# A change to a kernel

A Trainium2 kernel in raw Bass. Each change is traced through the code before it is run; then its result is given, and at the end why.

## The inputs

From the reference program:

~~~python
kernel_name = 'mk_sandwich_d1_jaxref_r4_6669b2'
~~~

The reference program's inputs, by name, type and shape:

~~~text
L0_attn_x: float32 [8, 512, 256]
L0_attn_w_q: float32 [256, 1024]
L0_attn_w_kv: float32 [256, 2048]
L0_attn_w_out: float32 [1024, 256]
L0_attn_b_out: float32 [256]
L0_attn_scale: float32 [1, 16, 1, 1]
L0_ffn_w1_w: float32 [1024, 256]
L0_ffn_w1_s: float32 [1024]
L0_ffn_w2_w: float32 [1024, 256]
L0_ffn_w2_s: float32 [1024]
L0_ffn_h1_w: float32 [1024, 1024]
L0_ffn_h1_s: float32 [1024]
L0_ffn_h2_w: float32 [1024, 1024]
L0_ffn_h2_s: float32 [1024]
L0_ffn_w3_w: float32 [256, 1024]
L0_ffn_w3_s: float32 [256]
~~~

## The kernel

This version passes the check below. Parts that the changes do not touch are left out, as marked.

~~~python
import concourse.bass as bass
from concourse import mybir
from contextlib import ExitStack
import numpy as np
B, S, D, H, DH = 8, 512, 256, 16, 64
HP = H // 2
NT = S // 128
HID = 1024
KH = HID // 128
EPS = 1e-5
TINY = 1e-24
TOP = 80.0
NG = B * H
NP = B * HP
# ... lines 15 to 22 stand in the diff
    def __init__(self, engine, sems):
        self.e, self.sems, self.seen = engine, sems, {}
    def wait_ge(self, name, value):
        if value > self.seen.get(name, 0):
            self.e.wait_ge(self.sems[name], value)
            self.seen[name] = value
class Semaphores(dict):
    def __init__(self, nc, ctx):
        super().__init__()
        self.nc, self.ctx = nc, ctx
    def __missing__(self, name):
        self[name] = self.ctx.enter_context(self.nc.semaphore("s_" + name))
# ... lines 35 to 38 left out
def slot(i):
    g, c = divmod(i, 2)
    return g, c, g // H, i % 8, i < NU
def tiles_of(i):
    todo = {6: [(i // 8 + 2, 0)], 0: [(i // 8 + 1, 1)], 1: [(i // 8 + 1, 2)], 2: [(i // 8 + 1, 3)]}.get(i % 8, [])
    return [NT * Q + t for Q, t in todo if Q < NQ]
def values_of(i):
    Q = i // 8 + 1
    return 2 * Q + i % 8 - 3 if i % 8 in (3, 4) and Q < NQ else None
def pair_of(i):
    n = 2 * (i // 8) + {0: 1, 5: 2}.get(i % 8, NP)
    return n if n < NP else None
def quad_of(i):
    n = (i - 15) // 8
    return n if i % 8 == 7 and 0 <= n < NQ else None
def bank_plan():
    order = [(u, -2) for u in [("x", 0), ("x", 1)] + [("qk", t) for t in range(NT)]]
    order += [(u, -1) for u in [("v", 0), ("Tk", 0), ("Tq", 0), ("v", 1), ("qk", NT)]]
    for i in range(SLOTS):
# ... lines 58 to 67 left out
        if i == NU - 3:
            order += [(("x3", 0), i), (("x3", 1), i)]
        if i in FLAG_AT:
            order.append((("flag", FLAG_AT.index(i)), i))
    order += [(("flag", 2), SLOTS), (("flag", 3), SLOTS)]
    order += [(("x3", n), SLOTS + n) for n in range(2, 2 * B)]
    plan, last, free = {}, {}, {0: -3, 1: -3, 2: -3}
    for n, (user, i) in enumerate(order):
        bank = user[1] % 2 if user[0] == "x3" else 2 if i == SLOTS else min(free, key=free.get)
# ... lines 77 to 80 left out
def wait_bank(q, user):
    bank, before = PLAN[user]
    if before is not None:
# ... lines 84 to 100 left out
        elif kind == "flag":
            q.wait_ge("flag", n + 1)
# ... lines 103 to 109 left out
def free0(q):
    q.wait_ge("v", 4 * 4 * B)
    q.wait_ge("qk", NQ * NT)
def free1(q):
    free0(q)
    q.wait_ge("Tq", NP)
    q.wait_ge("Tk", NP)
def free2(q):
    q.wait_ge("pv", NU)
    q.wait_ge("ph", NU)
    q.wait_ge("pl", NU)
    q.wait_ge("ssum", NQ * NT)
def free3(q):
    q.wait_ge("out", 2 * NQ)
    q.wait_ge("on", 2 * NP)
    q.wait_ge("nl", NP)
def free4(q):
    q.wait_ge("x1r", NT * B)
FIRST = {0: 0, 1: 4, 2: 12, 3: 20}
COUNT = {0: 4, 1: 8, 2: 8, 3: 2}
# ... lines 130 to 141 stand in the diff
    return 24 * b + 8 * n + m + 1
def last_bank(M, b, t):
    if b == B - 1:
        return (M.WB + M.TB)[t][:, 0:256]
    return M.WB[t // 2][:, (t % 2) * 256:(t % 2) * 256 + 256]
def wait_last(q, b, n):
    if n == 0:
        q.wait_ge("w3", NT * b)
    else:
        q.wait_ge("grp", grp(b, n - 1, KH - 1))
def sync_program(q, M):
    e, S = q.e, q.sems
# ... lines 154 to 163 left out
    def stack(n, odd):
        g, own = 2 * n + odd, slice(64 * odd, 64 * odd + 64)
# ... lines 166 to 170 left out
        e.dma_start(to[0:64, :, :], M.turned[own, 1:4, :].bitcast(f32)).then_inc(S[f"k{n % 2}{odd}0"], 16)
        e.dma_start(to[64:128, 0:2, :], M.turned[own, 0:3:2, :].bitcast(f32)).then_inc(S[f"k{n % 2}{odd}1"], 16)
    def take_sums(g):
        n, odd = divmod(g, 2)
        row, to = slice(64 - odd, 65 - odd), slice(64 * odd, 64 * odd + 64)
        q.wait_ge("ev", g + 1)
        q.wait_ge("rp", n - 1)
        e.dma_start(M.Dp[to, n % 2, :], M.Ev[row, g % 4, :].rearrange("p (a b) -> p a b", b=8)
                    ).then_inc(S[f"dp{n % 2}{odd}"], 16)
# ... lines 180 to 182 left out
    def spread_rec(n):
        q.wait_ge(f"rw{n % 2}", 16 * (n // 2 + 1))
        q.wait_ge("on", 2 * (n - 1))
        for odd in range(2):
            row = M.rows[n][64 * odd:64 * odd + 64, :].rearrange("a b -> (a b)").unsqueeze(0)
            e.dma_start(M.Rb[64 * odd:64 * odd + 64, n % 2, :], row.to_broadcast([64, 512])
                        ).then_inc(S[f"rb{n % 2}{odd}"], 16)
    def load_xr(b):
        q.wait_ge("x1", 16 * b)
# ... lines 192 to 194 left out
    def store_x1(b):
        q.wait_ge("x1r", NT * b + NT)
        e.dma_start(M.x1[b], M.xr[:, :, :]).then_inc(S["x1"], 16)
    def load_xv(b):
        if b >= 2:
            q.wait_ge(f"store{b % 2}", 16 * (b // 2))
        q.wait_ge("x1", 16 * (b + 1))
        free0(q)
        e.dma_start(M.xv[:, b % 2, :, :], M.x1[b]).then_inc(S[f"x1{b % 2}"], 16)
# ... lines 204 to 208 left out
    for name, dst, src in M.constants:
        e.dma_start(dst, src).then_inc(S["cst"], 16)
    for odd in (0, 1):
        stack(0, odd)
    for i in range(SLOTS):
        g, c, b, r, live = slot(i)
        i32_, pb = i % 32, i // 32 - 1
        if i in (5, 6):
            load_wo(i - 3)
        if i % 2 == 0 and 0 <= i // 2 - 2 < NG:
            take_sums(i // 2 - 2)
        if i % 4 == 0 and 0 <= i // 4 - 2 < NP:
            spread_rec(i // 4 - 2)
        if pair_of(i) is not None:
            stack(pair_of(i), 0)
        late = 2 if i % 8 == 2 else 1
        if i >= late and i % 8 in (2, 6) and pair_of(i - late) is not None:
            stack(pair_of(i - late), 1)
        if i % 4 == 3 and 0 <= i // 4 - 1 < NP:
            store_rec(i // 4 - 1)
        if i - NU == 10:
            store_x1(B - 1)
        if 0 <= pb < B - 1 and i32_ == 16:
            store_x1(pb)
        if i == 3:
            load_x(1)
        if b + 2 < B and i32_ == 27:
# ... lines 236 to 243 stand in the diff
        load_xv(b)
    for t0, t1 in ((0, NT - 1), (NT - 1, NT)):
        q.wait_ge("x2", NT * (B - 1) + t1)
        e.dma_start(M.out[B - 1][:, t0:t1, :], M.xv[:, (B - 1) % 2, t0:t1, :]).then_inc(S["last"], 16)
def pool_program(q, M):
    e, S = q.e, q.sems
    e.memset(M.ident[:, :], 0.0).then_inc(S["c0"])
    e.memset(M.half[:, :], -0.5).then_inc(S["c0"])
    e.memset(M.ones[:, :], 1.0).then_inc(S["one"])
    for part, value in enumerate((1.0, 0.0)):
        e.memset(M.V[:, :, part, 64:65].bitcast(f32), value).then_inc(S["vc"])
    q.wait_ge("c0", 2)
    e.affine_select(out=M.ident[:, :], in_=M.ident[:, :], compare_op=ALU.not_equal, fill=1.0, base=0,
                    pattern=[[-1, 128]], channel_multiplier=1).then_inc(S["c1"])
# ... lines 258 to 261 left out
    def norm_root(b):
        q.wait_ge("ve", b + 1)
        e.tensor_tensor(M.rd[:, :], M.ve[:, :], M.half[:, 0:NT], ALU.pow).then_inc(S["rd"])
    def head_root(u):
        ss, rs, qd = M.ss[:, u % 2, :], M.rs[:, u % 2, :], (u // NT) % 4
        q.wait_ge("ssum", u + 1)
        e.tensor_scalar_max(ss, ss, TINY).then_inc(S["smax"])
        q.wait_ge("smax", u + 1)
        q.wait_ge("qkn", u - 1)
        e.tensor_tensor(rs, ss, M.half[:, :], ALU.pow).then_inc(S["rs"])
        q.wait_ge("rs", u + 1)
        q.wait_ge("eq", 3)
        e.tensor_tensor(rs, rs, M.eq[:, qd, :, :, :].rearrange("p b c d -> p (b c d)"), ALU.mult).then_inc(S["rq"])
    def o_high(n):
# ... lines 276 to 281 stand in the diff
    def ln1b(b, t):
        q.wait_ge("rd", b + 1)
        e.tensor_scalar(M.xt[:, t, :], M.xt[:, t, :], M.mv[:, t, 0:1], M.rd[:, t:t + 1],
                        ALU.subtract, ALU.mult).then_inc(S["xn"])
    def add_x(b, t):
        q.wait_ge("yn", NT * b + t + 1)
        q.wait_ge("xr", 16 * (b + 1))
        e.tensor_tensor(M.xr[:, t, :], M.xr[:, t, :], M.y[:, t, :], ALU.add).then_inc(S["x1r"])
    def norm_root3(b):
        q.wait_ge("ve3", b + 1)
        e.tensor_tensor(M.rd[:, :], M.ve[:, :], M.half[:, 0:NT], ALU.pow).then_inc(S["rd3"])
# ... lines 293 to 296 left out
        q.wait_ge("ve4", B + t)
        e.tensor_tensor(M.rd2[:, t:t + 1], M.ve2[:, t:t + 1], M.half[:, 0:1], ALU.pow).then_inc(S["rd4"])
    def store(b):
        q.wait_ge("x2", NT * b + NT)
        e.dma_start(M.out[b], M.xv[:, b % 2, :, :]).then_inc(S[f"store{b % 2}"], 16)
    norm_root(0)
    for t in range(NT + 1):
        head_root(t)
    for i in range(SLOTS):
        g, c, b, r, live = slot(i)
        i32_, pb = i % 32, i // 32 - 1
# ... lines 308 to 314 stand in the diff
        if 0 <= pb < B - 1 and i32_ == 12:
            for t in range(NT):
                add_x(pb, t)
        for u in tiles_of(i):
# ... lines 319 to 328 stand in the diff
                if n == 1:
                    if b and m == NT - 1:
                        out_root4(b - 1)
                    elif b and m == KH - 1:
                        store(b - 1)
                if n == 2 and b + 1 < B and m == 2:
                    norm_root3(b + 1)
    for t in range(NT):
        last_root(t)
    q.wait_ge(f"store{B % 2}", 16 * (B // 2))
    q.wait_ge(f"store{(B - 1) % 2}", 16 * (B // 2 - 1))
    q.wait_ge("last", 32)
def act_program(q, M):
    e, S = q.e, q.sems
    e.dma_start(M.bb[:, :], M.bout).then_inc(S["bb"], 16)
    e.dma_start(M.es[:, :], M.scale).then_inc(S["sc"], 16)
    q.wait_ge("sc", 16)
# ... lines 346 to 385 left out
    def evacuate(g):
        q.wait_ge("pv", 2 * g + 2)
        q.wait_ge("on", 2 * (g // 2 - 1))
        q.wait_ge("wl", WPOS[6])
        e.activation(M.Ev[:, g % 4, :], M.OB[:, :], ACT.Copy).then_inc(S["ev"])
    def copy_piece(n):
        raw, src = M.raw[n], M.pieces[n]
        e.dma_start(raw, src).then_inc(S["raw"], 16)
    def load_piece(n):
        layer = layer_of(n)
        if layer < 2:
            free_quad(q, NQ - 4 + n // 3)
        else:
# ... lines 399 to 404 stand in the diff
            q.wait_ge("xT3", 2 * b + k + 1)
            if b:
                q.wait_ge("grp", grp(b - 1, 0, KH - 1))
            free1(q)
            e.activation(M.xh3[:, k, :], M.TB[bank][:, :], ACT.Copy).then_inc(S["xh3"])
    def gate(b, n, m):
        u = m % 2
        q.wait_ge("grp", grp(b, n, m))
        q.wait_ge("cst", 64)
        if n == 0:
            q.wait_ge("ed", 8 * b + m - 1)
            free1(q)
            e.activation(M.gg[:, u, :], M.FB[(2 * m) % 4][:, :], ACT.Silu,
                         scale=M.sc["s1"][:, m:m + 1]).then_inc(S["ea"])
        else:
            q.wait_ge("hl", hcount(b, n, m) - 2)
            e.activation(M.hr[:, u, :], M.FB[m % 4][:, :], ACT.Gelu,
                         scale=M.sc["t1" if n == 1 else "t2"][:, m:m + 1]).then_inc(S["ea"])
    def high0(b, m):
        q.wait_ge("ed", 8 * b + m + 1)
        q.wait_ge("w3", NT * b)
        (free3 if b % 2 else free2)(q)
        e.activation(M.hh[b % 2][:, m, :], M.hr[:, m % 2, :], ACT.Copy).then_inc(S["hh0"])
# ... lines 428 to 441 left out
    for i in range(SLOTS):
# ... lines 443 to 448 left out
            p_high(i)
        if i % 2 and 0 <= i // 2 - 1 < NG:
            evacuate(i // 2 - 1)
        if i < 3:
            split_w(4 + i)
        if i in (5, 6, 12, 13):
            split_wo(i - 5 if i < 7 else i - 10)
        for u in tiles_of(i):
            square(u)
        if values_of(i) is not None:
            v_high(values_of(i))
# ... lines 460 to 469 stand in the diff
            load_piece(LOADS.index(i))
        if i == NU - 3:
# ... lines 472 to 479 stand in the diff
                gate(b, n, m)
                if n == 0 and m == KH - 1:
# ... lines 482 to 490 stand in the diff
        for odd in range(2):
            for part in range(2):
                q.wait_ge(f"k{n % 2}{odd}{part}", 16 * (n // 2 + 1))
def vector_program(q, M):
    e, S = q.e, q.sems
    def scales():
        e.memset(M.eq[:, :, :, :, :].rearrange("p a b c d -> p (a b c d)"), 1.0).then_inc(S["eq"])
        q.wait_ge("es", 1)
        for j in range(2):
            q.wait_ge("eq", 1)
            e.tensor_copy(M.eq[:, :, j, 0, :], M.es[:, :].rearrange("p (a b d) -> p a b d", a=4, b=2)[:, :, j, :]
                          ).then_inc(S["eq"])
        e.tensor_scalar(M.sh[:, :], M.es[:, :], -1.0, TOP, ALU.mult, ALU.add).then_inc(S["sh"])
        q.wait_ge("sh", 1)
        e.tensor_scalar_min(M.sh[:, :], M.sh[:, :], 0.0).then_inc(S["sh"])
    def stats(src, t, st, mv, name, n):
        e.bn_stats(st[:, t, :], src).then_inc(S[name + "a"])
        q.wait_ge(name + "a", n)
        e.bn_aggr(mv[:, t, :], st[:, t, :]).then_inc(S[name + "b"])
    def ln1(b, t):
        q.wait_ge("x", 16 * (b + 1))
        q.wait_ge("xn", NT * b)
        stats(M.xt[:, t, :], t, M.st, M.mv, "ln1", NT * b + t + 1)
        if t == NT - 1:
            q.wait_ge("ln1b", NT * b + NT)
            e.tensor_scalar_add(M.ve[:, :], M.mv[:, :, 1], EPS).then_inc(S["ve"])
    def ln1b(b, t):
        q.wait_ge("rd", b + 1)
        e.tensor_scalar(M.xt[:, t, :], M.xt[:, t, :], M.mv[:, t, 0:1], M.rd[:, t:t + 1],
                        ALU.subtract, ALU.mult).then_inc(S["xn"])
    def x_low(b, k):
# ... lines 522 to 524 left out
        e.tensor_tensor(M.xl[:, k, :], M.G[bank][:, :], M.xh[:, k, :].bitcast(f32), ALU.subtract).then_inc(S["xl"])
    def split_w(n):
        qd, k = divmod(n, 2)
        q.wait_ge("wh", WPOS[n])
        e.tensor_tensor(M.wl[:, qd, k, :], M.stage[n], M.wh[:, qd, k, :].bitcast(f32),
                        ALU.subtract).then_inc(S["wl"])
    def split_wo(k):
        o = slice(2 * k, 2 * k + 2)
        q.wait_ge("wh", 9 + k)
        e.tensor_tensor(M.ol[:, o, :], M.ostage[k % 2], M.oh[:, o, :].bitcast(f32), ALU.subtract).then_inc(S["wl"])
# ... lines 535 to 538 left out
    def head_scale(u):
# ... lines 540 to 545 left out
        e.tensor_tensor(M.qk[:, Q % 2, t, :].rearrange("p (h d) -> p h d", d=DH),
                        M.G[bank][:, :].rearrange("p (h d) -> p h d", d=DH), r, ALU.mult).then_inc(S["qkn"])
    def v_low(n):
# ... lines 549 to 551 left out
        for src, hi, lo in M.v_move(bank, n):
            e.tensor_tensor(lo, src, hi.bitcast(f32), ALU.subtract).then_inc(S["vl"])
    def turn_low(n, j):
# ... lines 555 to 558 left out
        e.tensor_tensor(M.turned[:, low, :], M.G[bank][:, :], M.turned[:, high, :].bitcast(f32), ALU.subtract
                        ).then_inc(S["tlk" if j else "tlq"])
    def p_low(u):
        q.wait_ge("ph", u + 1)
        q.wait_ge("pv", u - 2)
        e.tensor_tensor(M.Pl[:, u % 3, :], M.P[:, u % 2, :], M.Ph[:, u % 3, :].bitcast(f32),
                        ALU.subtract).then_inc(S["pl"])
    def invert(n):
        for odd in range(2):
            q.wait_ge(f"dp{n % 2}{odd}", 16 * (n // 2 + 1))
        if n >= 2:
            q.wait_ge(f"rw{n % 2}", 16 * (n // 2))
        e.reciprocal(M.Rp[:, n % 2, :], M.Dp[:, n % 2, :]).then_inc(S["rp"])
    def normal(n):
        q.wait_ge("nl", n - 1)
        for odd in range(2):
            own = slice(64 * odd, 64 * odd + 64)
            q.wait_ge(f"rb{n % 2}{odd}", 16 * (n // 2 + 1))
            q.wait_ge("ev", 2 * n + odd + 1)
            e.tensor_tensor(M.on[own, n % 2, :], M.Ev[own, (2 * n + odd) % 4, :], M.Rb[own, n % 2, :],
                            ALU.mult).then_inc(S["on"])
    def o_low(n):
        q.wait_ge("nh", n + 1)
        q.wait_ge("out", 2 * (n // 2) - 2)
        e.tensor_tensor(M.nl[:, n % 2, :], M.on[:, n % 2, :], M.nh[:, n % 2, :].bitcast(f32),
                        ALU.subtract).then_inc(S["nl"])
    def add_part(Q, half):
        n = 2 * Q + half
        y = M.y[:, 2 * half:2 * half + 2, :]
        q.wait_ge("out", n + 1)
        if Q % 4 == 0:
            q.wait_ge("bb", 16)
            q.wait_ge("wl", WPOS[7])
            q.wait_ge("x1r", NT * (Q // 4))
        q.wait_ge("yb", n - 1)
        e.tensor_tensor(y, M.G[PLAN["y", n][0]][:, :].rearrange("p (a b) -> p a b", a=2),
                        y if Q % 4 else M.bb[:, :].unsqueeze(1).to_broadcast([128, 2, 256]), ALU.add).then_inc(S["yb"])
    def finish(b, t):
        q.wait_ge("yb", 8 * b + 7 + t // 2)
        stats(M.y[:, t, :], t, M.st2, M.mv2, "ln2", NT * b + t + 1)
        if t == NT - 1:
            q.wait_ge("ln2b", NT * b + NT)
            e.tensor_scalar_add(M.ve2[:, :], M.mv2[:, :, 1], EPS).then_inc(S["ve2"])
    def out_scale(b, t):
        q.wait_ge("rd2", b + 1)
        e.tensor_scalar(M.y[:, t, :], M.y[:, t, :], M.mv2[:, t, 0:1], M.rd2[:, t:t + 1],
                        ALU.subtract, ALU.mult).then_inc(S["yn"])
    def finish2(b, t):
        out_scale(b, t)
        q.wait_ge("yn", NT * b + t + 1)
        q.wait_ge("xr", 16 * (b + 1))
        e.tensor_tensor(M.xr[:, t, :], M.xr[:, t, :], M.y[:, t, :], ALU.add).then_inc(S["x1r"])
    def count_piece(n):
        layer = layer_of(n)
        q.wait_ge(f"f{n}", 16)
        q.wait_ge("cnt", n)
        words = M.flat_place[n].bitcast(mybir.dt.uint16)
        e.tensor_scalar(M.junk[:, :], words[:, 0:2048:2], 0.0, None, ALU.not_equal, ALU.add,
                        accum_out=M.cnt[:, n:n + 1]).then_inc(S["cnt"])
        if n + 1 == FIRST[layer] + COUNT[layer]:
            q.wait_ge("cnt", n + 1)
            e.reduce_sum(M.tot[:, layer:layer + 1], M.cnt[:, FIRST[layer]:n + 1], AX.X).then_inc(S["tot"])
    def flag(layer):
        q.wait_ge("fsum", layer + 1)
        bank = PLAN["flag", layer][0]
        e.tensor_copy(M.flag[:, layer:layer + 1], M.G[bank][:, 0:1]).then_inc(S["flag"])
        if layer == 3:
            q.wait_ge("flag", 4)
            e.reduce_sum(M.any[:, :], M.flag[:, :], AX.X).then_inc(S["any"])
    def norm3(b, t):
        q.wait_ge(f"x1{b % 2}", 16 * (b // 2 + 1))
        q.wait_ge("xn3", NT * b)
        stats(M.xv[:, b % 2, t, :], t, M.st, M.mv, "ln3", NT * b + t + 1)
        if t == NT - 1:
            q.wait_ge("ln3b", NT * b + NT)
            e.tensor_scalar_add(M.ve[:, :], M.mv[:, :, 1], EPS).then_inc(S["ve3"])
    def norm3b(b, t):
        q.wait_ge("rd3", b + 1)
        q.wait_ge("xT3", 2 * b)
        free1(q)
        e.tensor_scalar(M.xn[:, t, :], M.xv[:, b % 2, t, :], M.mv[:, t, 0:1], M.rd[:, t:t + 1],
                        ALU.subtract, ALU.mult).then_inc(S["xn3"])
    def x3_low(b):
        for k in range(2):
            bank = PLAN["x3", 2 * b + k][0]
            q.wait_ge("xh3", 2 * b + k + 1)
            e.tensor_tensor(M.xl3[:, k, :], M.TB[bank][:, :], M.xh3[:, k, :].bitcast(f32),
                            ALU.subtract).then_inc(S["xl3"])
    def gate(b, m):
        u = m % 2
        q.wait_ge("grp", grp(b, 0, m))
        q.wait_ge("ea", hcount(b, 0, m))
        q.wait_ge("hl", hcount(b, 0, m) - 2)
        e.scalar_tensor_tensor(out=M.hr[:, u, :], in0=M.FB[(2 * m + 1) % 4][:, :], scalar=M.sc["s2"][:, m:m + 1],
                               in1=M.gg[:, u, :], op0=ALU.mult, op1=ALU.mult).then_inc(S["ed"])
    def halves(b, n, m):
        dst = (b + n) % 2
        hi, lo, raw = M.hh[dst][:, m, :], M.hl[dst][:, m, :], M.hr[:, m % 2, :]
        if n == 0:
            q.wait_ge("hh0", 8 * b + m + 1)
        else:
            q.wait_ge("ea", hcount(b, n, m))
            wait_last(q, b, n)
            (free3 if dst else free2)(q)
            e.tensor_copy(hi, raw).then_inc(S["hh"])
            q.wait_ge("hh", 16 * b + 8 * (n - 1) + m + 1)
        wait_last(q, b, n)
        (free3 if dst else free2)(q)
        e.tensor_tensor(lo, raw, hi.bitcast(f32), ALU.subtract).then_inc(S["hl"])
    def finish4(b, t):
        q.wait_ge("w3", NT * b + (t + 1 if b == B - 1 else NT))
        q.wait_ge("s3", 16)
        q.wait_ge("x2", NT * b)
        free4(q)
        e.tensor_tensor(M.yf[:, t, :], last_bank(M, b, t), M.s3b[:, :], ALU.mult).then_inc(S["wy"])
        q.wait_ge("wy", NT * b + t + 1)
        stats(M.yf[:, t, :], t, M.st2, M.mv2, "ln4", NT * b + t + 1)
        if b == B - 1:
            q.wait_ge("ln4b", NT * b + t + 1)
            e.tensor_scalar_add(M.ve2[:, t:t + 1], M.mv2[:, t, 1:2], EPS).then_inc(S["ve4"])
        elif t == NT - 1:
            q.wait_ge("ln4b", NT * b + NT)
            e.tensor_scalar_add(M.ve2[:, :], M.mv2[:, :, 1], EPS).then_inc(S["ve4"])
    def finish4b(b, t):
        q.wait_ge("rd4", b + 1 + (t if b == B - 1 else 0))
        e.tensor_scalar(M.yf[:, t, :], M.yf[:, t, :], M.mv2[:, t, 0:1], M.rd2[:, t:t + 1],
                        ALU.subtract, ALU.mult).then_inc(S["yn4"])
        q.wait_ge("yn4", NT * b + t + 1)
        e.tensor_tensor(M.xv[:, b % 2, t, :], M.xv[:, b % 2, t, :], M.yf[:, t, :], ALU.add).then_inc(S["x2"])
# ... lines 688 to 696 left out
    head_sums(0)
    for t in range(1, NT):
        head_sums(t)
        head_scale(t - 1)
    head_scale(NT - 1)
    v_low(0)
    split_w(2)
    turn_low(0, 1)
    turn_low(0, 0)
    split_w(3)
    v_low(1)
# ... lines 708 to 716 stand in the diff
        if 0 <= i - 1 < NU:
            p_low(i - 1)
        if i < 3:
# ... lines 720 to 728 stand in the diff
                finish(pb, t)
            if i32_ == 12:
                for t in range(NT):
                    out_scale(pb, t)
        if b + 1 < B:
            for t in {3: (0,), 4: (1, 2, 3)}.get(i32_, ()):
                ln1(b + 1, t)
            if i32_ == 21:
                x_low(b + 1, 1)
        for u in tiles_of(i):
            head_sums(u)
        if values_of(i) is not None:
            v_low(values_of(i))
        if pair_of(i) is not None:
            turn_low(pair_of(i), 1)
# ... lines 744 to 782 stand in the diff
                if n == 0:
                    gate(b, m)
                if n or m == KH - 1:
# ... lines 786 to 791 stand in the diff
                if b == 0 and n == 2 and m in (1, 2):
                    count_piece(FIRST[3] + m - 1)
                if b == 0 and n and m == 5:
                    flag(n + 1)
                if n == 1 and b:
                    if m < NT:
                        finish4(b - 1, m)
                    else:
                        finish4b(b - 1, m - NT)
                if n == 2 and b + 1 < B:
                    if m in (1, 2):
                        norm3(b + 1, 2 * m - 2)
                        norm3(b + 1, 2 * m - 1)
                    if m in (4, 5):
                        norm3b(b + 1, 2 * m - 8)
                        norm3b(b + 1, 2 * m - 7)
# ... lines 808 to 814 left out
def tensor_program(q, M):
    e, S = q.e, q.sems
    def x_turn(b, k):
        bank = wait_bank(q, ("x", 2 * b + k))
        q.wait_ge("c1", 1)
        for t in range(NT):
            q.wait_ge("xn", NT * b + t + 1)
            d = e.transpose(M.G[bank][:, t * 128:(t + 1) * 128], M.xt[:, t, k * 128:(k + 1) * 128], M.ident[:, :])
        d.then_inc(S["xT"])
    def project(t, qd, c0, c1, ps):
        xs = slice(t * 128, (t + 1) * 128)
# ... lines 826 to 868 left out
    def values(u):
        g, c = divmod(u, 2)
        Q = g // 4
# ... lines 872 to 876 left out
        q.wait_ge("ev", g)
# ... lines 878 to 884 left out
    def outp(Q, half):
        bank = wait_bank(q, ("y", 2 * Q + half))
        q.wait_ge("nl", 2 * Q + 2)
        q.wait_ge("wh", WO_ALL)
        q.wait_ge("wl", WO_ALL)
        for t in (2 * half, 2 * half + 1):
            ts = slice(t * 128, (t + 1) * 128)
            ps = M.G[bank][:, (t % 2) * 256:(t % 2) * 256 + 256]
            for p in range(2):
                for m, (l, r) in enumerate(((M.nh, M.oh), (M.nl, M.oh), (M.nh, M.ol))):
                    d = e.matmul(ps, l[:, p, ts], r[:, 2 * (Q % 4) + p, :], start=p == 0 and m == 0,
                                 stop=p == 1 and m == 2, skip_group_check=True)
        d.then_inc(S["out"])
    def turn3(b):
        for k in range(2):
            bank = wait_bank(q, ("x3", 2 * b + k))
            q.wait_ge("xn3", NT * b + NT)
            for t in range(NT):
                d = e.transpose(M.TB[bank][:, t * 128:(t + 1) * 128], M.xn[:, t, k * 128:(k + 1) * 128],
                                M.ident[:, :])
            d.then_inc(S["xT3"])
    def wait_group(b, n, m):
# ... lines 907 to 911 left out
        elif n == 0:
            q.wait_ge("exp", NU - 1 + m)
# ... lines 914 to 921 left out
        if m == 0:
            q.wait_ge("flag", n + 1)
            if n == 0:
                q.wait_ge("xl3", 2 * b + 2)
    def flag_sum(layer):
        bank = wait_bank(q, ("flag", layer))
        q.wait_ge("tot", layer + 1)
        q.wait_ge("one", 1)
        e.matmul(M.G[bank][:, 0:1], M.ones[:, :], M.tot[:, layer:layer + 1], start=True, stop=True
                 ).then_inc(S["fsum"])
    def kind(rounded):
        return f32r if rounded else f32
    def group(b, n, m, rounded):
        ms, to = slice(m * 128, (m + 1) * 128), kind(rounded)
        wait_group(b, n, m)
        if n == 0:
            for j, f in enumerate((M.f1, M.f2)):
                ps = M.FB[(2 * m + j) % 4][:, :]
                for k in range(2):
                    w = f[:, k, ms].bitcast(to)
                    e.matmul(ps, w, M.xh3[:, k, :].bitcast(to), start=k == 0, stop=False)
                    d = e.matmul(ps, w, M.xl3[:, k, :].bitcast(to), start=False, stop=k == 1)
                d.then_inc(S["grp"])
            return
        f, src = (M.f3, M.f4)[n - 1], (b + n - 1) % 2
        ps = M.FB[m % 4][:, :]
        for k in range(KH):
            q.wait_ge("hl", hcount(b, n - 1, k))
            w = f[:, k, ms].bitcast(to)
# ... lines 951 to 967 stand in the diff
        for t in range(NT):
            ts = slice(t * 128, (t + 1) * 128)
            ps = last_bank(M, b, t)
            for k in range(KH):
                q.wait_ge("hl", hcount(b, 2, k))
                if t == 0 and k == 0:
                    q.wait_ge("yb", 2 * NQ)
                    q.wait_ge("ev", NG)
                    q.wait_ge("wy", NT * b)
                w = M.f5[:, k, :].bitcast(to)
# ... lines 978 to 993 stand in the diff
                group(b, n, m, rounded)
        if b + 1 < B:
            turn3(b + 1)
        last_tiles(b, rounded)
    def other_batches():
        q.wait_ge("any", 1)
# ... lines 1000 to 1009 stand in the diff
    x_turn(0, 0)
    x_turn(0, 1)
    for t in range(NT):
        qk_tile(t)
    v_tiles(0)
    turn(0, 1)
# ... lines 1016 to 1022 stand in the diff
        if 0 <= i - 2 < NU:
            values(i - 2)
        for u in tiles_of(i):
            qk_tile(u)
        if values_of(i) is not None:
            v_tiles(values_of(i))
        if pair_of(i) is not None:
            turn(pair_of(i), 1)
            turn(pair_of(i), 0)
        if quad_of(i) is not None:
            outp(quad_of(i), 0)
            outp(quad_of(i), 1)
        if b + 1 < B and i % 32 in (19, 20):
# ... lines 1036 to 1051 stand in the diff
        first = 8 * (n // 2 % 2) + 4 * (n % 2)
        hi, lo = (self.V[:, first:first + 4, part, :] for part in range(2))
        src = self.G[bank][:, :].rearrange("p (a b d) -> p a b d", a=4, b=2)
        return [(src[:, :, odd, :], hi[:, :, 65 * odd:65 * odd + 64], lo[:, :, 65 * odd:65 * odd + 64])
                for odd in range(2)]
    def v_operands(self, Q, jt, k):
        at, odd = 8 * (Q % 2) + 2 * jt + k // 2, k % 2
        return self.V[:, at, 0, odd:odd + 128], self.V[:, at, 1, odd:odd + 128]
def attention_memory(M, sb):
    w = sb("w", [128, 4, 2, 2, 768], f32r)
    M.wh, M.wl = w[:, :, 0, :, :], w[:, :, 1, :, :]
    M.xt = sb("xt", [128, NT, 256], f32)
    M.xh = sb("xh", [128, 2, 512], f32r)
    M.xl = sb("xl", [128, 2, 512], f32r)
    M.qk = sb("qk", [128, 2, NT, 512], f32)
    M.sq = sb("sq", [128, 512], f32)
    M.V = sb("V", [128, 2 * NT * 2, 2, 129], f32r)
    M.turned = sb("turned", [128, 4, 512], f32r)
    M.stack = sb("stack", [128, 3, 3, 512], f32r)
    M.P = sb("P", [128, 2, 1024], f32)
    M.Ph = sb("Ph", [128, 3, 1024], f32r)
    M.Pl = sb("Pl", [128, 3, 1024], f32r)
    work = sb("work", [128, 8, 512], f32)
    M.Ev, M.Rb, M.on = work[:, 0:4, :], work[:, 4:6, :], work[:, 6:8, :]
    M.nh = sb("nh", [128, 2, 512], f32r)
    M.nl = sb("nl", [128, 2, 512], f32r)
    M.oh = sb("oh", [128, HP, 256], f32r)
    M.ol = sb("ol", [128, HP, 256], f32r)
    M.y = sb("y", [128, NT, 256], f32)
    M.xr = sb("xr", [128, NT, 256], f32)
    M.bb = sb("bb", [128, 256], f32)
    M.es = sb("es", [128, H], f32)
    M.sh = sb("sh", [128, H], f32)
    M.eq = sb("eq", [128, 4, 2, 2, 2], f32)
    M.ss = sb("ss", [128, 2, 8], f32)
    M.rs = sb("rs", [128, 2, 8], f32)
    M.Dp = sb("Dp", [128, 2, 8], f32)
    M.Rp = sb("Rp", [128, 2, 8], f32)
    flat = work[:, :, :].rearrange("p a b -> p (a b)")
    M.stage = ([M.P[:, i, 0:768] for i in range(2)] + [flat[:, i * 768:(i + 1) * 768] for i in range(5)]
               + [M.y[:, :, :].rearrange("p a b -> p (a b)")[:, 0:768]])
    M.ostage = [M.xr[:, 0:2, :], M.xr[:, 2:4, :]]
def feed_forward_memory(M, sb):
    M.f1 = sb("f1", [128, 2, HID], f32r)
    M.f2 = sb("f2", [128, 2, HID], f32r)
    M.f3 = sb("f3", [128, KH, HID], f32r)
    M.xv = sb("xv", [128, 2, NT, D], f32)
    M.xn = sb("xn", [128, NT, D], f32)
    M.xh3 = sb("xh2", [128, 2, 512], f32r)
    M.xl3 = sb("xl2", [128, 2, 512], f32r)
    M.gg = sb("gg", [128, 2, 512], f32)
    M.hr = sb("hr", [128, 2, 512], f32)
    hh0 = sb("hh0", [128, KH, 512], f32r)
    hl0 = sb("hl0", [128, KH, 512], f32r)
    M.f4 = sb("f4", [128, KH, HID], f32r)
    hh1 = sb("hh1", [128, KH, 512], f32r)
    hl1 = sb("hl1", [128, KH, 512], f32r)
    M.f5 = sb("f5", [128, KH, D], f32r)
    M.yf = sb("yf", [128, NT, D], f32)
    M.s3b = sb("s3b", [128, D], f32)
    M.hh, M.hl = (hh0, hh1), (hl0, hl1)
def build(nc, x, wqkv, wout, bout, scale, w1, w2, h1, h2, w3, s1, s2, t1, t2, s3, out):
    M = Memory()
    M.x, M.wqkv, M.wout, M.bout, M.scale, M.s3, M.out = x, wqkv, wout, bout, scale, s3, out
    M.rows = nc.dram_tensor("rows", (NP, 128, 8), f32, kind="Internal").ap()
    M.x1 = nc.dram_tensor("x1", (B, 128, NT, 256), f32, kind="Internal").ap()
    raw = [nc.dram_tensor(name, s, f32, kind="Internal").ap() for name, s in (
        ("raw1", (128, 2, HID)), ("raw2", (128, 2, HID)), ("raw3", (128, KH, HID)), ("raw4", (128, KH, HID)),
        ("raw5", (128, KH, D)))]
    with ExitStack() as ctx:
        sems = Semaphores(nc, ctx)
        def on(stack):
            return lambda name, shape, dt: stack.enter_context(nc.sbuf_tensor(name, shape, dt))
        M.SB = [ctx.enter_context(nc.psum_tensor(f"pair{i}", [128, 1024], f32)) for i in range(2)]
        M.G = [ctx.enter_context(nc.psum_tensor(f"bank{i}", [128, 512], f32)) for i in range(3)]
        M.OB = ctx.enter_context(nc.psum_tensor("bank3", [128, 512], f32))
        M.FB = [M.SB[i][:, j * 512:j * 512 + 512] for i in range(2) for j in range(2)]
        M.TB, M.WB = M.G[0:2], [M.G[2], M.OB]
        sb = on(ctx)
        M.ident, M.half = sb("ident", [128, 128], f32), sb("half", [128, 8], f32)
        M.cnt, M.tot = sb("cnt", [128, PIECES], f32), sb("tot", [128, 4], f32)
        M.ones, M.junk = sb("ones", [128, 128], f32), sb("junk", [128, 1024], mybir.dt.uint8)
        M.flag, M.any, M.pre = sb("flag", [128, 4], f32), sb("any", [128, 1], f32), sb("pre", [128, 1], f32)
        M.sc = {n: sb("c" + n, [128, KH], f32) for n in ("s1", "s2", "t1", "t2")}
        M.constants = [(n, M.sc[n][:, :], a) for n, a in (("s1", s1), ("s2", s2), ("t1", t1), ("t2", t2))]
        M.st, M.mv = sb("st3", [128, NT, 6], f32), sb("mv3", [128, NT, 2], f32)
        M.ve, M.rd = sb("ve3", [128, NT], f32), sb("rd3", [128, NT], f32)
        M.st2, M.mv2 = sb("st4", [128, NT, 6], f32), sb("mv4", [128, NT, 2], f32)
        M.ve2, M.rd2 = sb("ve4", [128, NT], f32), sb("rd4", [128, NT], f32)
        with ExitStack() as a:
            attention_memory(M, on(a))
        with ExitStack() as a:
            feed_forward_memory(M, on(a))
        M.pieces, M.raw, M.place, M.flat_place = [], [], [], []
        for w, r, f in zip((w1, w2, h1, h2, w3), raw, (M.f1, M.f2, M.f3, M.f4, M.f5)):
            step = 1024 // w.shape[2]
            for k in range(0, w.shape[1], step):
                ks = slice(k, k + step)
# ... lines 1150 to 1169 left out
def kernel(**inputs):
# ... lines 1171 to 1184 left out
    arrays = {
# ... lines 1186 to 1192 left out
        "s1": cols(g["ffn_w1_s"]), "s2": cols(g["ffn_w2_s"]),
# ... lines 1194 to 1204 left out
~~~

## The check

Each version is built for the chip and then run in the instruction-level simulator with its race detector on. The run must end, and the outputs must be finite and agree with the reference within bounds. A version can fail by a data race, a semaphore race, a deadlock, NaN or inf, wrong values, a read of memory that it has not written, or a refusal by the build. The simulator fills memory that was never written with NaN and refuses most reads of bytes that still belong to an earlier tile. The race detector takes semaphore waits and drains, with what follows from them, as order. Queue order serves between TensorE's matmuls and transposes, except in the row-tile case below; on another engine it does not order a compute instruction's write after an earlier compute instruction's read, whatever the distance. It also counts as data races, when nothing orders them, two engines on one PSUM bank and 32-partition quadrant, reads included; two matmuls from different row tiles of one tiling mode into one bank and quadrant; and two Pool instructions in which different Q7 cores both read or both write the same 16 partitions, the cores being counted from each operand's start partition. A wait on an engine's compute instruction covers its earlier compute instructions. Most reads of SBUF or PSUM bytes last written under another tensor's name are refused, padding included.

## Change 1, to the kernel above

~~~diff
--- before.py
+++ after.py
@@ -15,8 +15,8 @@
 NQ = B * 4
 NU = 2 * NG
 SLOTS = NU + 13
-HEAD = NU + 2
 FLAG_AT = (246, 257)
+LATE = NP - 3
 f32, f32r, i32 = mybir.dt.float32, mybir.dt.float32r, mybir.dt.int32
 ALU, ACT, AX = mybir.AluOpType, mybir.ActivationFunctionType, mybir.AxisListType
 class Queue:
@@ -130,12 +130,11 @@
 PIECES = 22
 def layer_of(n):
     return 0 if n < 4 else 1 if n < 12 else 2 if n < 20 else 3
-LOADS = (223, 226, 227, 231, 234, 235, 239, 242, 243, 247, 250, 251) + tuple(NU + 3 + n for n in range(10))
-COUNTS = (228, 230, 231, 238, 243, 244, 246, 247, 248, 252, 253, 254)
+LOADS = (223, 226, 227, 231, 234, 235, 239, 242, 243, 247, 250, 251)
+COUNTS = (228, 230, 231, 235, 238, 239, 242, 246, 247)
 def copy_at(i):
     n, r = divmod(i - 11, 8)
     return n if r == 0 and 0 <= n < PIECES else None
-MS = ((0, 1), (2,), (3,), (4,), (5,), (6,), (7,))
 def grp(b, n, m):
     return 32 * b + (2 * m + 2 if n == 0 else 8 + 8 * n + m + 1)
 def hcount(b, n, m):
@@ -236,8 +235,6 @@
             load_x(b + 2)
         if live and i32_ == 28:
             load_xr(b)
-        if i == NU - 11:
-            load_xv(0)
     free4(q)
     e.dma_start(M.s3b[:, :], M.s3).then_inc(S["s3"], 16)
     for b in range(1, B):
@@ -276,6 +273,25 @@
         q.wait_ge("on", 2 * n + 2)
         q.wait_ge("out", 2 * (n // 2) - 2)
         e.tensor_copy(M.nh[:, n % 2, :], M.on[:, n % 2, :]).then_inc(S["nh"])
+    def normal(n):
+        q.wait_ge("nl", n - 1)
+        for odd in range(2):
+            own = slice(64 * odd, 64 * odd + 64)
+            q.wait_ge(f"rb{n % 2}{odd}", 16 * (n // 2 + 1))
+            q.wait_ge("ev", 2 * n + odd + 1)
+            q.wait_ge("on", 2 * n + odd)
+            e.tensor_tensor(M.on[own, n % 2, :], M.Ev[own, (2 * n + odd) % 4, :], M.Rb[own, n % 2, :],
+                            ALU.mult).then_inc(S["on"])
+    def o_low(n):
+        q.wait_ge("nh", n + 1)
+        q.wait_ge("out", 2 * (n // 2) - 2)
+        e.tensor_tensor(M.nl[:, n % 2, :], M.on[:, n % 2, :], M.nh[:, n % 2, :].bitcast(f32),
+                        ALU.subtract).then_inc(S["nl"])
+    def norm3b(t):
+        q.wait_ge("rd3", 1)
+        free1(q)
+        e.tensor_scalar(M.xn[:, t, :], M.xv[:, 0, t, :], M.mv[:, t, 0:1], M.rd[:, t:t + 1],
+                        ALU.subtract, ALU.mult).then_inc(S["xn3"])
     def out_root(b):
         q.wait_ge("ve2", b + 1)
         e.tensor_tensor(M.rd2[:, :], M.ve2[:, :], M.half[:, 0:NT], ALU.pow).then_inc(S["rd2"])
@@ -308,7 +324,11 @@
         if b + 1 < B and i32_ == 5:
             norm_root(b + 1)
         if i % 4 == 1 and 0 <= i // 4 - 2 < NP:
+            if i // 4 - 2 >= LATE:
+                normal(i // 4 - 2)
             o_high(i // 4 - 2)
+            if i // 4 - 2 >= LATE:
+                o_low(i // 4 - 2)
         if b + 1 < B and i32_ in (5, 12):
             for t in (0, 1) if i32_ == 5 else (2, 3):
                 ln1b(b + 1, t)
@@ -319,10 +339,11 @@
             head_root(u)
         if 0 <= pb < B - 1 and i32_ == 11:
             out_root(pb)
-        if i - NU == 8:
-            out_root(B - 1)
-        if i == NU - 7:
+        if i == NU - 6:
             norm_root3(0)
+            for t in range(NT):
+                norm3b(t)
+    out_root(B - 1)
     for b in range(B):
         for n in range(3):
             for m in range(KH):
@@ -399,6 +420,10 @@
             (free2 if layer == 2 else free3)(q)
         q.wait_ge("raw", 16 * PIECES)
         e.dma_start(M.place[n].bitcast(f32), M.raw[n]).then_inc(S[f"f{n}"], 16)
+    def load_xv0():
+        q.wait_ge("x1", 16)
+        free0(q)
+        e.dma_start(M.xv[:, 0, :, :], M.x1[0]).then_inc(S["x10"], 16)
     def x3_high(b):
         for k in range(2):
             bank = PLAN["x3", 2 * b + k][0]
@@ -460,10 +485,11 @@
         if pair_of(i) is not None:
             turn_high(pair_of(i), 1)
             turn_high(pair_of(i), 0)
-        if HEAD <= i < HEAD + 7:
-            for m in MS[i - HEAD]:
-                gate(0, 0, m)
-                high0(0, m)
+        if i == NU:
+            q.wait_ge("cst", 64)
+            e.activation(M.pre[:, :], M.sc["s1"][:, 0:1], ACT.Silu).then_inc(S["pre"])
+        if i == NU - 10:
+            load_xv0()
         if copy_at(i) is not None:
             copy_piece(copy_at(i))
         if i in LOADS:
@@ -472,8 +498,6 @@
             x3_high(0)
     for b in range(B):
         for n in range(3):
-            if n == 0 and b == 0:
-                continue
             for m in range(KH):
                 if n == 0 and m == KH - 1:
                     high0(b, m - 1)
@@ -482,9 +506,13 @@
                     high0(b, m)
                 elif n == 0 and m:
                     high0(b, m - 1)
+                if b == 0 and n == 0:
+                    load_piece(FIRST[2] + m)
+                if b == 0 and n == 1 and m in (4, 5):
+                    load_piece(FIRST[3] + m - 4)
         if b + 1 < B:
             x3_high(b + 1)
-            q.wait_ge("pre", b)
+            q.wait_ge("pre", b + 1)
             e.activation(M.pre[:, :], M.sc["s1"][:, 0:1], ACT.Silu).then_inc(S["pre"])
 def wait_stacked(q, n):
     if n >= 0:
@@ -708,9 +736,9 @@
     head_sums(NT)
     split_w(7)
     head_scale(NT)
-    for i in range(SLOTS):
+    for i in range(NU + 2):
         g, c, b, r, live = slot(i)
-        i32_, pb, tail, n = i % 32, i // 32 - 1, i - NU, i // 4 + 1
+        i32_, pb, n = i % 32, i // 32 - 1, i // 4 + 1
         early = i % 4 == 1 and i32_ != 21
         if b + 1 < B and i32_ == 21:
             x_low(b + 1, 0)
@@ -720,9 +748,9 @@
             split_w(4 + i)
         if i in (5, 6, 12, 13):
             split_wo(i - 5 if i < 7 else i - 10)
-        if i % 4 == 2 and 0 <= n - 3 < NP:
+        if i % 4 == 2 and 0 <= n - 3 < LATE:
             o_low(n - 3)
-        if early and 0 <= n - 3 < NP:
+        if early and 0 <= n - 3 < LATE:
             normal(n - 3)
         if 0 <= pb < B - 1:
             for t in {8: (0, 1), 10: (2,), 11: (3,)}.get(i32_, ()):
@@ -744,39 +772,24 @@
             turn_low(pair_of(i), 0)
         for u in tiles_of(i - 1) if i else []:
             head_scale(u)
-        if i % 4 == 1 and not early and 0 <= n - 3 < NP:
+        if i % 4 == 1 and not early and 0 <= n - 3 < LATE:
             normal(n - 3)
         if i % 4 == 3 and 0 <= n - 2 < NP:
             invert(n - 2)
         if quad_of(i) is not None:
             add_part(quad_of(i), 0)
             add_part(quad_of(i), 1)
-        if tail == 8:
-            for t in range(NT):
-                finish(B - 1, t)
-        if tail == 9:
-            for t in range(NT):
-                finish2(B - 1, t)
-        if HEAD <= i < HEAD + 7:
-            for m in MS[i - HEAD]:
-                gate(0, m)
-                halves(0, 0, m)
         if i in COUNTS:
             count_piece(COUNTS.index(i))
-        if i - 1 in FLAG_AT:
-            flag(FLAG_AT.index(i - 1))
-        if i in (NU - 9, NU - 8):
-            norm3(0, 2 * (i - NU + 9))
-            norm3(0, 2 * (i - NU + 9) + 1)
-        if i in (NU - 6, NU - 5):
-            norm3b(0, 2 * (i - NU + 6))
-            norm3b(0, 2 * (i - NU + 6) + 1)
+        if i == FLAG_AT[0] + 1:
+            flag(0)
+        if i in (NU - 8, NU - 7):
+            norm3(0, 2 * (i - NU + 8))
+            norm3(0, 2 * (i - NU + 8) + 1)
         if i == NU - 3:
             x3_low(0)
     for b in range(B):
         for n in range(3):
-            if n == 0 and b == 0:
-                continue
             for m in range(KH):
                 if n == 0 and m == KH - 1:
                     halves(b, n, m - 1)
@@ -786,6 +799,21 @@
                     halves(b, n, m)
                 elif m:
                     halves(b, n, m - 1)
+                if b == 0 and n == 0 and m in (1, 2, 3):
+                    count_piece(8 + m)
+                if b == 0 and n == 0 and m == 4:
+                    invert(NP - 1)
+                if b == 0 and n == 0 and m == 6:
+                    flag(1)
+                if b == 0 and n == 1 and m == 4:
+                    add_part(NQ - 1, 0)
+                    add_part(NQ - 1, 1)
+                if b == 0 and n == 1 and m == 6:
+                    for t in range(NT):
+                        finish(B - 1, t)
+                if b == 0 and n == 2 and m == 3:
+                    for t in range(NT):
+                        finish2(B - 1, t)
                 if b == 0 and n == 1 and m < 4:
                     count_piece(FIRST[2] + 2 * m)
                     count_piece(FIRST[2] + 2 * m + 1)
@@ -951,17 +979,23 @@
             e.matmul(ps, w, M.hh[src][:, k, :].bitcast(to), start=k == 0, stop=False)
             d = e.matmul(ps, w, M.hl[src][:, k, :].bitcast(to), start=False, stop=k == KH - 1)
         d.then_inc(S["grp"])
-    def groups(b, n, ms):
+    def first_layer(n, rounded):
+        for m in range(KH):
+            group(0, n, m, rounded)
+            if n == 1 and m == 1:
+                outp(NQ - 1, 0)
+                outp(NQ - 1, 1)
+            if m == 5:
+                flag_sum(n + 1)
+    def first_batch(n):
         q.wait_ge("flag", n + 1)
         word = e.value_load(M.flag[0:1, n:n + 1].bitcast(i32))
         seen = dict(q.seen)
         with e.If(word != 0):
-            for m in ms:
-                group(b, n, m, False)
+            first_layer(n, False)
         q.seen = dict(seen)
         with e.Else():
-            for m in ms:
-                group(b, n, m, True)
+            first_layer(n, True)
         q.seen = seen
     def last_tiles(b, rounded):
         src, to = b % 2, kind(rounded)
@@ -978,16 +1012,6 @@
                 e.matmul(ps, M.hh[src][:, k, ts].bitcast(to), w, start=k == 0, stop=False)
                 d = e.matmul(ps, M.hl[src][:, k, ts].bitcast(to), w, start=False, stop=k == KH - 1)
             d.then_inc(S["w3"])
-    def last_layer(b):
-        q.wait_ge("flag", 4)
-        word = e.value_load(M.flag[0:1, 3:4].bitcast(i32))
-        seen = dict(q.seen)
-        with e.If(word != 0):
-            last_tiles(b, False)
-        q.seen = dict(seen)
-        with e.Else():
-            last_tiles(b, True)
-        q.seen = seen
     def layers(b, rounded):
         for n in range(3):
             for m in range(KH):
@@ -1000,10 +1024,12 @@
         word = e.value_load(M.any[0:1, 0:1].bitcast(i32))
         seen = dict(q.seen)
         with e.If(word != 0):
+            last_tiles(0, False)
             for b in range(1, B):
                 layers(b, False)
         q.seen = dict(seen)
         with e.Else():
+            last_tiles(0, True)
             for b in range(1, B):
                 layers(b, True)
         q.seen = seen
@@ -1016,7 +1042,7 @@
     turn(0, 0)
     v_tiles(1)
     qk_tile(NT)
-    for i in range(SLOTS):
+    for i in range(NU + 2):
         g, c, b, r, live = slot(i)
         if live:
             scores(i)
@@ -1036,16 +1062,11 @@
             x_turn(b + 1, i % 32 - 19)
         if i == NU - 3:
             turn3(0)
-        if HEAD <= i < HEAD + 7:
-            groups(0, 0, MS[i - HEAD])
-        if i in FLAG_AT:
-            flag_sum(FLAG_AT.index(i))
-    for n in (1, 2):
-        groups(0, n, range(6))
-        flag_sum(n + 1)
-        groups(0, n, range(6, KH))
+        if i == FLAG_AT[0]:
+            flag_sum(0)
+    for n in range(3):
+        first_batch(n)
     turn3(1)
-    last_layer(0)
     other_batches()
 class Memory:
     def v_move(self, bank, n):
~~~

### Trace

Step 1. Hunks in order, with B=8, NG=128, NP=64, NQ=32, NU=256, SLOTS=269.
- Constants: `HEAD` goes; `LATE = NP - 3` = 61.
- `LOADS` falls to 12 entries and `COUNTS` to 9; `MS` goes.
- Sync: `load_xv(0)` leaves slot 245; the tail stays `free4`, `s3b`, then `load_xv(b)` for b from 1.
- Pool: new `normal`, `o_low`, `norm3b` (on, nl, xn; semaphores on, nl, xn3); pairs 61 to 63 run there; `norm_root3(0)` is at slot 250; `out_root(7)` follows the loop.
- ACT: `load_xv0` at slot 246, the `pre` Silu at slot 256, batch 0 gates in the common loop, pieces 12 to 21 loaded there.
- DVE: the loop ends at slot 257; `invert(63)`, `add_part(31)`, `finish(7)`, `finish2(7)`, pieces 9 to 11 and `flag(1)` move into batch 0's layers.
- PE: the loop ends at 257; `outp(31)` and flag sums 1 to 3 move into `first_layer`; `last_tiles(0)` moves under `any`.

Step 2. Are any slots lost by shortening the PE loop? `values(i - 2)` reaches 255 at i=257. `quad_of` gives 30 at i=255 and would give 31 at i=263, which `first_layer(1)` covers after m=1. `turn3(0)` is at 253 and `flag_sum(0)` at 246. The planned order flag 1 (257), y 62/63 (263), flag 2 and flag 3 matches the new issue order. Nothing is dropped here.

Step 3. DVE: `invert` at i%4==3 gives 62 at i=255; 63 would be at 259 and is now at b=0, n=0, m=4. It waits `dp10` and `dp11`, whose last writers are `take_sums(126)` (sync slot 256) and `take_sums(127)` (258). The latter wants `ev` 128, made by ACT at slot 257, before ACT's batch loop. It also wants `rp` ≥ 62, met by `invert(61)`. So it can run.

Step 4. Piece counts: slots 228 to 247 count pieces 0 to 8, and `count_piece(8 + m)` for m=1,2,3 counts 9, 10, 11. Layer 0's total comes with piece 3 at slot 235, before `flag_sum(0)`. Layer 1's comes at m=3, before PE's `flag_sum(1)` after group 5, and `flag(1)` reads it at m=6. Pieces 12 to 19 are loaded at n=0 by ACT and counted at n=1; 20 and 21 are loaded at n=1, m=4,5 and counted at n=2. The counts agree.

Step 5. Can the shared `on` count be met by either engine? DVE makes 61 pairs, 122 increments. Pool's first `normal(61)` waits `q.wait_ge("on", 2 * n + odd)` = 122, its second half waits 123, so the increments are in one line. That wait also orders the halves. Operands are SBUF, legal for Pool.

Step 6. The same for `nl`: Pool's `normal(62)` waits `nl` ≥ 61. Could Pool's own `o_low(61)` supply it while DVE's `o_low(60)` is pending? DVE issues `o_low(60)` at slot 250 and `invert(61)` at slot 251. Pool's `normal(61)` waits `rb1*`, which follows the reciprocal's round trip through `rows`. The body of `store_rec` is left out, but it has to store what `invert` made; given that, a wait on `invert(61)` covers the earlier DVE `o_low(60)`. No race is seen here.

Step 7. Pool's `norm3b` at slot 250 waits `rd3` 1, which rests on `ve3` from DVE slot 249, after all four `norm3(0, t)`. `free1` covers the overlay by xn. The read of xv is covered through the same statistics. `xT3` at b=0 would be 0, so its absence changes nothing. The `x10` source is ACT's DMA, behind `x1` 16 and `free0`.

Step 8. Batch 0, layer 1: DVE's `halves(0,1,0)` needs `free3`, so `out` 64, `on` 128, `nl` 64. PE issues `outp(31)` after group (0,1,1); that wants `nl` 64 from Pool slot 261, fed by sync's spread at slot 260 and by `invert(63)` of Step 3. Groups (0,1,0) and (0,1,1) need only layer 0's halves. That chain moves. `add_part(31)` at n=1, m=4 and `finish(7)` at m=6 then give `ve2` 8, and Pool's `out_root(7)` follows.

Step 9. Who raises `x1r` to its last value? Pool's `add_x(pb, t)` runs for `0 <= pb < B - 1`, seven batches, 28 increments. The remaining four come only from `finish2(7, t)`. Its printed call is `if b == 0 and n == 2 and m == 3`, on DVE.

Step 10. Who needs them? Sync at slot 266 runs `store_x1(B - 1)`, which waits `x1r` ≥ 4·7+4 = 32. After the loop `free4(q)` asks for the same 32. Only after these does sync reach `load_xv(1)`, the sole source of `x11`'s first 16. Sync's waits hold its stream, so no `load_xv(1)` is issued while `x1r` is 28.

Step 11. What does DVE do before m=3 of n=2? The unchanged lines `if n == 2 and b + 1 < B: if m in (1, 2): norm3(b + 1, 2 * m - 2)` call `norm3(1, 0)` at b=0, m=1. It opens with `q.wait_ge(f"x1{b % 2}", 16 * (b // 2 + 1))`, that is `x11` ≥ 16. The `seen` table has no `x11` yet, so the wait is emitted. DVE stops there, two trips before `finish2(7)`.
The cycle: DVE at `norm3(1,0)` waits `x11`; sync waits `x1r` 32; `x1r` 32 needs DVE's m=3. No branch or timing breaks it. Before the change `finish2` ran at tail 9, ahead of all this.

Step 12. Other places: ACT's `pre` waits are b+1 with one increment at slot 256, which match. `last_tiles(0)` under `any` comes later than the stall. PE's `seen` is restored around both branches, each with equal increments.

Step 13. Weighing: the wait cycle of Steps 9 to 11 is certain on every schedule, and no earlier race was found; the shared `nl` count is the nearest one and rests on a left-out line. The forecast is a hang in batch 0's third layer, with DVE on `x11` and sync on `x1r`.

Verdict before the run: it deadlocks (chance of passing: 3 in 100).

### Result

The version failed with a data race.

~~~text
RaceCondition: Single-core race (core 0)
WRITE(nh) without proper synchronization with prior op READ(nh) which is PE instruction #5392, but this WRITE is only synchronized with PE instructions through #5389.
Prior Instruction I-18577 :  PE Matmult out=[dt.float32@bank2_set:[[512, 128], [1, 256]]] in=[dt.float32r@ol_set+1024:[[2048, 128], [1, 256]], dt.float32r@nh_set:[[1024, 128], [1, 128]]] start_tensor_calc=False stop_tensor_calc=False tile_size=(128, 128) tile_position=(0, 0) 
Current Instruction I-2638 :  PL TensorCopy wait:S[s_out]>=60 out=[dt.float32r@nh_set:[[1024, 128], [1, 512]]] in=[dt.float32@work_set+3072:[[4096, 128], [1, 512]]]  update:S[s_nh]++1
~~~

## Trying a fix

Pool's TensorCopy is `o_high(62)`: `S[s_out]>=60` is `2 * (n // 2) - 2`, and `work_set+3072` is `on` half 0. The Matmult reads `nh` half 0 with `ol` chunk 4, so it belongs to `outp(30, 0)`; `out` 60 covers only quads 0 to 29. Before, DVE's `add_part(30)` waited `out` 62 at slot 255, ahead of `normal(62)` at 257, and `on` carried that. The change calls `normal(62)` on Pool; its chain likely rests on `invert(62)`, which precedes `add_part(30)`. `o_high` and Pool's `o_low` must wait `2 * (n // 2)`; DVE's `o_low` still follows its `add_part`. Behind it stands the deadlock of Steps 9 to 11: `finish2` must precede `norm3(1, 0)`, hence m=0 of layer 2.

~~~diff
--- before.py
+++ after.py
@@ -272,5 +272,5 @@
     def o_high(n):
         q.wait_ge("on", 2 * n + 2)
-        q.wait_ge("out", 2 * (n // 2) - 2)
+        q.wait_ge("out", 2 * (n // 2))
         e.tensor_copy(M.nh[:, n % 2, :], M.on[:, n % 2, :]).then_inc(S["nh"])
     def normal(n):
@@ -285,5 +285,5 @@
     def o_low(n):
         q.wait_ge("nh", n + 1)
-        q.wait_ge("out", 2 * (n // 2) - 2)
+        q.wait_ge("out", 2 * (n // 2))
         e.tensor_tensor(M.nl[:, n % 2, :], M.on[:, n % 2, :], M.nh[:, n % 2, :].bitcast(f32),
                         ALU.subtract).then_inc(S["nl"])
@@ -812,5 +812,5 @@
                     for t in range(NT):
                         finish(B - 1, t)
-                if b == 0 and n == 2 and m == 3:
+                if b == 0 and n == 2 and m == 0:
                     for t in range(NT):
                         finish2(B - 1, t)
~~~

With `out` 62, Pool's writes for pairs 62 and 63 follow both halves of `outp(30)`, which needs only `nl` 62 from Pool slot 253, so the wait closes no cycle. At m=0, `finish2(7)` needs `rd2` 8, fed by `finish(7)` in layer 1, and raises `x1r` to 32 before DVE asks for `x11`. The risk is another order that DVE's old sequence supplied, or one resting on left-out lines; a pass is the likelier end. Chance of passing: 77 in 100.

The patched version passed the check.

The run confirms that the three hunks together pass; none was tested alone, and the patched version was not run on a chip. The `out` 62 wait cures the race. In Pool's `o_low` it orders nothing more, since `o_high` has already waited for it. For `finish2(7)`, `m=0` was a choice: at `m=1` the call would also stand before `norm3(1, 0)`. DVE's `o_low` still prints the short bound; its `nh` wait on `o_high` and DVE's own earlier `add_part` cover the rest. That the chain rests on `invert(62)` was a guess, marked likely, because the body of `store_rec` is left out. That `outp(30)` "needs only" `nl` 62 was too strong: it also waits on `wh` and `wl` and calls `wait_bank`, which is partly left out.

## Why change 1 failed

A write over a reused slot must be ordered after another engine's last read of it, by waits or drains or by what follows from them. The message applies this rule. The Trainium skill's architecture page calls the engines independent and unsynchronised access to the same memory a real hazard. A late PE could read pair 62 as pair 60 on a chip (not run).

The trace in hindsight. Step 6 looked too narrowly. It asked who raises `nl`, followed the `rb1*` chain for pair 61 and wrote "No race is seen here", which answers that question alone. It never compared the `out` bound in `o_high` and `o_low` with PE's reads of `nh` and `nl`. Pair 61 is safe if that chain holds, because `add_part(29)` at slot 247 precedes `invert(61)` at 251. On the same footing pair 63 is covered, because `invert(63)` comes after `add_part(30)`. Only pair 62 falls between, and running it by hand would have shown 60 against 62.

Step 13's "no earlier race was found" rests on that gap. Step 8's "need only layer 0's halves" leaves out `flag` 2, which `first_batch(1)` waits for and DVE's `flag(1)` raises in layer 0; the chain still moves.

The cycle of Steps 9 to 11 holds on the printed lines, but no run shows it. It lies in layer 2 of batch 0, after the race at slot 257, so Step 13 should not have forecast it as the first failure. The patched version does not have it.

To carry over. When a producer moves to another engine, recompute every slot-reuse wait of the moved work and of its consumers against the last reader. A wait one round short may have been held up by the old engine's other waits in program order.
